# A change to a kernel

A Trainium2 kernel in raw Bass. Each change is traced through the code before it is run; then its result is given, and at the end why.

## The inputs

The reference program's inputs, by name, type and shape:

~~~text
x: float32 [6250, 256]
src: int32 [100000]
dst: int32 [100000]
edge_attr_64: float32 [100000, 64]
edge_type_6: int32 [100000]
edge_weight: float32 [100000]
node_type_3: int32 [6250]
L0_gnn_ln_g: float32 [256]
L0_gnn_ln_b: float32 [256]
L0_gnn_Wq: float32 [256, 256]
L0_gnn_bq: float32 [256]
L0_gnn_Wk: float32 [256, 256]
L0_gnn_bk: float32 [256]
L0_gnn_Wv: float32 [256, 256]
L0_gnn_bv: float32 [256]
L0_gnn_Wo: float32 [256, 256]
L0_gnn_bo: float32 [256]
L0_gnn_Wdk: float32 [256, 64]
L0_gnn_bdk: float32 [256]
L0_gnn_Wdv: float32 [256, 64]
L0_gnn_bdv: float32 [256]
L1_gnn_Wk: float32 [3, 256, 256]
L1_gnn_bk: float32 [3, 256]
L1_gnn_Wq: float32 [3, 256, 256]
L1_gnn_bq: float32 [3, 256]
L1_gnn_Wv: float32 [3, 256, 256]
L1_gnn_bv: float32 [3, 256]
L1_gnn_Wa: float32 [3, 256, 256]
L1_gnn_ba: float32 [3, 256]
L1_gnn_rel_pri: float32 [6, 4]
L1_gnn_rel_att: float32 [6, 4, 64, 64]
L1_gnn_rel_msg: float32 [6, 4, 64, 64]
L1_gnn_skip: float32 [3]
L1_gnn_ln_g: float32 [3, 256]
L1_gnn_ln_b: float32 [3, 256]
~~~

## The kernel

This version passes the check below. Parts that the changes do not touch are left out, as marked.

~~~python
from contextlib import ExitStack
import numpy as np
import concourse.bass as bass
from concourse import mybir
F32 = mybir.dt.float32
F32R = mybir.dt.float32r
BF16 = mybir.dt.bfloat16
I32 = mybir.dt.int32
ALU = mybir.AluOpType
ACT = mybir.ActivationFunctionType
AX = mybir.AxisListType.X
ds = bass.ds
P = 128
N, E, D, R = 6250, 100000, 256, 64
TYPES, RELS, HEADS = 3, 6, 4
DK = D // HEADS
HALF = D // P
# ... lines 18 to 43 left out
class Item:
    def __init__(self, i, off, unroll):
        self.i, self.off, self.unroll = i, off, unroll
    def slot(self, depth):
        return self.off % depth
    def prev(self, n=1):
        return Item(self.i, self.off - n, self.unroll)
# ... lines 51 to 59 left out
def wait(eng, sem, item, lag=0, per=1, extra=0):
    value = item.count(lag, per, extra)
    if not (isinstance(value, int) and value <= 0):
        eng.wait_ge(sem, value)
# ... lines 64 to 132 left out
        before = nc.snapshot_sems()
# ... lines 134 to 139 left out
        c.update(w1=w1, w1_loaded=w1_loaded)
# ... lines 141 to 147 left out
        c.update(w2=w2, w2_loaded=w2_loaded)
        edges_1(nc, c)
        nodes_out(nc, c)
def prepare(nc, c):
# ... lines 152 to 154 left out
    with ExitStack() as ctx:
# ... lines 156 to 218 left out
        with nc.Block() as block:
# ... lines 220 to 283 left out
            def _(dve):
# ... lines 285 to 376 left out
                for j in range(0, GROUPS, LANE_STEP):
                    some = slice(j, j + LANE_STEP)
# ... lines 379 to 396 left out
                link(dve.tensor_tensor(len_f[:], hi_f[:], lo_f, ALU.subtract))
# ... lines 398 to 401 left out
                link(dve.tensor_tensor(hi0_f[:], hi0_f[:], lo0_f[:], ALU.subtract))
# ... lines 403 to 418 left out
def nodes_0(nc, c):
# ... lines 420 to 422 left out
    with ExitStack() as ctx:
        def sb(name, shape, dt=F32):
            return ctx.enter_context(nc.sbuf_tensor(name, shape, dt))
        def ps(name, shape):
            return ctx.enter_context(nc.psum_tensor(name, shape, F32))
# ... lines 428 to 444 left out
        xnT_p = [ps(f"xnT_p{k}", [P, HALF, GROUP]) for k in range(2)]
        q_p = [ps(f"q_p{k}", [GROUP, D]) for k in range(2)]
        kv_p = [ps(f"kv_p{k}", [GROUP, 2 * D]) for k in range(2)]
# ... lines 448 to 456 left out
        qkv_summed, q_ready, kv_ready = sem("qkv0_summed"), sem("q0_ready"), sem("kv0_ready")
# ... lines 458 to 460 left out
        with nc.Block() as block:
# ... lines 462 to 494 left out
            def _(pool):
# ... lines 496 to 504 left out
                def last_part(it):
                    k = it.slot(4)
                    wait(pool, q_first, it)
                    pool.tensor_tensor(q_parts[k][0:GROUP, D:2 * D].bitcast(F32R), q[k][:], q_parts[k][0:GROUP, 0:D],
                                       ALU.subtract).then_inc(q_last, 1)
                run_stages(pool, GROUPS, ((2, residual), (7, last_part)), UN)
            @block.scalar
            def _(act):
# ... lines 513 to 541 left out
                def first_part(it):
                    k = it.slot(4)
                    wait(act, q_ready, it)
                    if not (isinstance(it.i, int) and it.index < UN):
                        act.wait_ge(q_stored[k], it.round(0) * 16)
                    act.copy(q_parts[k][0:GROUP, 0:D].bitcast(F32R), q[k][:]).then_inc(q_first, 1)
# ... lines 548 to 550 left out
            def _(dve):
# ... lines 552 to 592 left out
                def bias_q(it):
# ... lines 594 to 596 left out
                    dve.tensor_tensor(q[k][:], q_p[k % 2][:], b_qkv[0:GROUP, 0:D], ALU.add).then_inc(q_ready, 1)
# ... lines 598 to 611 left out
            def _(pe):
# ... lines 613 to 621 left out
                def project(it):
                    k = it.slot(4)
                    wait(pe, xnT_ready, it, per=HALF)
                    wait(pe, q_ready, it, 2)
                    wait(pe, kv_ready, it, 2)
                    for j in range(HALF):
                        pe.matmul(q_p[k % 2][:], xnT[k][:, j, :], w_qkv[:, j, 0:D], start=j == 0, stop=j == HALF - 1)
# ... lines 629 to 633 left out
def edges_0(nc, c):
    sem, sems = c["sem"], c["sems"]
    w0 = c["w0"]
    with ExitStack() as ctx:
        def sb(name, shape, dt=F32):
            return ctx.enter_context(nc.sbuf_tensor(name, shape, dt))
        def ps(name, shape, dt=F32):
            return ctx.enter_context(nc.psum_tensor(name, shape, dt))
# ... lines 642 to 667 left out
        gates_p = [ps(f"gates_p{t}", [P, 2 * D]) for t in range(T0)]
        qe_p = ps("qe_p", [P, T0, D])
        hotT_p = ps("hotT_p", [GROUP, T0, P], BF16)
        sum_p = ps("sum_p", [GROUP, 2, D])
# ... lines 672 to 685 left out
        with nc.Block() as block:
            @block.sync
            def _(sp):
# ... lines 689 to 699 left out
                def load(it):
# ... lines 701 to 730 left out
                    sp.reg_alu(done, 1, done, ALU.subtract)
# ... lines 732 to 762 left out
            def _(act):
                steps = chunk_steps(act, c["steps0"])
                def split_lead(it):
# ... lines 766 to 768 left out
                    act.copy(lead[k][:], feat[s][:]).then_inc(lead_ready, 1)
                def hot_out(it):
# ... lines 771 to 773 left out
                    act.copy(hotT[k][:], hotT_p[:]).then_inc(hotT_ready, 1)
# ... lines 775 to 801 left out
            def _(dve):
# ... lines 803 to 814 left out
                dve.tensor_tensor(w_rest[:], w_raw[:], w_lead[:], ALU.subtract).then_inc(w_ready, 1)
                for h in range(2):
                    row = slice(h * R + BIAS_REST, h * R + BIAS_REST + 1)
                    dve.tensor_tensor(b_rows[row, :], b_raw[row, :], b_lead[row, :], ALU.subtract).then_inc(w_ready, 1)
                steps = chunk_steps(dve, c["steps0"])
                def one_hot(it):
# ... lines 821 to 827 left out
                def same_block(it):
                    s = it.slot(U)
                    last = s if isinstance(it.i, int) and it.index == 0 else it.prev().slot(U)
# ... lines 831 to 838 left out
                def split_rest(it):
# ... lines 840 to 842 left out
                    dve.tensor_tensor(rest[k][:], feat[s][:], lead[k][:], ALU.subtract).then_inc(rest_ready, 1)
# ... lines 844 to 853 left out
                def add_total(it):
# ... lines 855 to 859 left out
                    dve.scalar_tensor_tensor(total[s][:], total[it.prev().slot(U)][:], keep[s][:],
# ... lines 861 to 876 left out
                run_chunks(dve, steps, ((2, q_times_k), (2, messages), (2, scores), (0, one_hot), (0, same_block),
                                        (0, split_rest), (2, weights), (3, add_total)))
            @block.tensor
            def _(pe):
                pe.wait_ge(w_ready, 3)
                steps = chunk_steps(pe, c["steps0"])
                def turn(it):
                    wait(pe, hot_ready, it)
                    wait(pe, hotT_ready, it, 1)
                    for t in range(T0):
                        ins = pe.transpose(hotT_p[:, t, :], hot[it.slot(4)][:, t, :], ident16[:])
                    ins.then_inc(hotT_turned, 1)
                def edge_gates(it):
                    k = it.slot(2)
                    wait(pe, rest_ready, it)
                    for pair in range(PAIR):
                        for at in (2 * pair, 2 * pair + 1):
                            if not (isinstance(it.i, int) and it.index == 0):
                                pe.wait_ge(gates_ready, it.count(2, T0, at + 1))
                        tiles = [(TILE_ORDER[2 * pair + h], slice(h * R, (h + 1) * R)) for h in range(2)]
                        for t, rows in tiles:
                            pe.matmul(gates_p[t][:], ones_r[rows, :], b_rows[rows, :], start=True, stop=False)
                        for t, rows in tiles:
                            pe.matmul(gates_p[t][:], lead[k][rows, pair, :], w_lead[rows, :], start=False, stop=False)
                        for t, rows in tiles:
                            pe.matmul(gates_p[t][:], lead[k][rows, pair, :], w_rest[rows, :], start=False, stop=False)
                        for t, rows in tiles:
                            pe.matmul(gates_p[t][:], rest[k][rows, pair, :], w_lead[rows, :],
                                      start=False, stop=True).then_inc(gates_summed, 1)
                def q_of_edges(it):
                    k, s = it.slot(2), it.slot(U)
                    wait(pe, hotT_ready, it)
                    wait(pe, qk_ready, it, 1)
                    for t in range(T0):
                        for j in range(2):
                            ins = pe.matmul(qe_p[:, t, :], hotT[k][:, t, :],
                                            q_blk[s][0:GROUP, j * D:(j + 1) * D].bitcast(F32R),
                                            start=j == 0, stop=j == 1)
                    ins.then_inc(qe_ready, 1)
                def sum_messages(it):
                    k = it.slot(2)
                    wait(pe, hot_w_ready, it)
                    wait(pe, msg_ready, it)
                    wait(pe, total_ready, it, 1)
                    for t in range(T0):
                        ins = pe.matmul(sum_p[:, k, :], hot_w[k][:, t, :], msg[k][:, t, :],
                                        start=t == 0, stop=t == T0 - 1)
                    ins.then_inc(msg_summed, 1)
                run_chunks(pe, steps, ((1, edge_gates), (3, sum_messages), (1, q_of_edges), (0, turn)))
def nodes_1(nc, c):
    sem, sems = c["sem"], c["sems"]
    w0 = c["w0"]
    UN = 4
    KINDS = TYPES * HALF
    with ExitStack() as ctx:
        def sb(name, shape, dt=F32):
            return ctx.enter_context(nc.sbuf_tensor(name, shape, dt))
        def ps(name, shape):
            return ctx.enter_context(nc.psum_tensor(name, shape, F32))
        w_o, w_raw, a_raw, prior, bias = (c["w1"][name] for name in ("w_o", "w_kvq1", "a_rel", "prior", "b_kvq1"))
        w_lead, w_rest = sb("w1_lead", [P, KINDS, 3 * D], F32R), sb("w1_rest", [P, KINDS, 3 * D], F32R)
        a_lead, a_rest = sb("a_lead", [P, HALF, RELS, P], F32R), sb("a_rest", [P, HALF, RELS, P], F32R)
        who_in = [sb(f"who_in{k}", [P, 2], I32) for k in range(UN)]
        who_out = [sb(f"who_out{k}", [P, 2], I32) for k in range(UN)]
        agg_xh = [sb(f"agg_xh{k}", [P, 2 * D]) for k in range(UN)]
        aggT = [sb(f"aggT{k}", [P, HALF, P]) for k in range(2)]
        x1h1 = [sb(f"x1h1_{k}", [P, 2 * D]) for k in range(UN)]
        x1, h1 = [t[:, 0:D] for t in x1h1], [t[:, D:2 * D] for t in x1h1]
        stat = [sb(f"stat_h1_{k}", [P, 6]) for k in range(UN)]
        mv = [sb(f"mv_h1_{k}", [P, 2]) for k in range(UN)]
        std = [sb(f"std_h1_{k}", [P, 1]) for k in range(UN)]
        rstd = [sb(f"rstd_h1_{k}", [P, 1]) for k in range(UN)]
        shift = [sb(f"shift_h1_{k}", [P, 1]) for k in range(UN)]
        hT_lead = [sb(f"hT_lead{k}", [P, HALF, P], F32R) for k in range(2)]
        hT_rest = [sb(f"hT_rest{k}", [P, HALF, P], F32R) for k in range(2)]
        kv = [sb(f"kv1{k}", [P, 2 * D]) for k in range(UN)]
        q = [sb(f"q1{k}", [P, D]) for k in range(2)]
        qT_lead = [sb(f"qT_lead{k}", [P, HALF, P], F32R) for k in range(2)]
# ... lines 955 to 967 stand in the diff
        aggT_turned, aggT_ready, out_summed = sem("aggT_turned"), sem("aggT_ready"), sem("out_summed")
        x1_ready, stat_ready, mean_ready, std_ready = sem("x1_ready"), sem("stat1"), sem("mean1"), sem("std1")
        rstd_ready, shift_ready, h1_ready = sem("rstd1"), sem("shift1"), sem("h1_ready")
        hT_turned, hT_lead_ready, hT_split = sem("hT_turned"), sem("hT_lead"), sem("hT_split")
        kv_summed, kv_ready, q_summed, q_ready = sem("kv1_summed"), sem("kv1_ready"), sem("q1_summed"), sem("q1_ready")
        qT_turned, qT_lead_ready, qT_split = sem("qT_turned"), sem("qT_lead"), sem("qT_split")
        rel_summed, rel_act, rel_dve = sem("rel_summed"), sem("rel_act"), sem("rel_dve")
        x_stored, kv_stored, rel_stored = sems("x1_stored", UN), sems("kv1_stored", UN), sems("qrel_stored", 2)
        held = sem("node1_held")
        qrel_rows = c["qrel_d"].rearrange("(n r) d -> n (r d)", r=RELS)
        def of_head(k, h):
            return qrel[k][:].rearrange("n (r h e) -> n r h e", r=RELS, h=HEADS)[:, :, h, :]
        def rounds(eng, sem_list, it, depth, per=16):
            if not (isinstance(it.i, int) and it.index < depth):
                if depth == UN:
                    eng.wait_ge(sem_list[it.slot(UN)], it.round(0) * per)
                else:
                    wait_pair(eng, sem_list, it)
        with nc.Block() as block:
            @block.sync
            def _(sp):
                def load_in(it):
                    k = it.slot(UN)
                    rows = ds(it.index * P, P)
                    rounds(sp, gathered, it, UN)
                    sp.sem_inc(held, 1)
                    sp.dma_start(who_in[k][:], c["who_d"][rows, :]).then_inc(who_in_loaded[k], 16)
                def load_out(it):
                    k = it.slot(UN)
                    rows = ds(it.index * P, P)
                    rounds(sp, kv_stored, it, UN)
                    sp.sem_inc(held, 1)
                    if not (isinstance(it.i, int) and it.index < UN):
                        wait_pair(sp, rel_stored, it.prev(2))
                        sp.sem_inc(held, 1)
                    sp.dma_start(who_out[k][:], c["who_d"][rows, :]).then_inc(who_out_loaded[k], 16)
                def store_x(it):
                    k = it.slot(UN)
                    rows = ds(it.index * P, P)
                    wait(sp, h1_ready, it)
                    sp.sem_inc(held, 1)
                    sp.dma_start(c["x1h1_d"][rows, :], x1h1[k][:]).then_inc(x_stored[k], 16)
                run_stages(sp, BATCHES, ((0, load_in), (5, store_x), (4, load_out)), UN)
                for k in range(UN):
                    sp.wait_ge(x_stored[k], 16 * len(range(k, BATCHES, UN)))
                    sp.wait_ge(kv_stored[k], 16 * len(range(k, BATCHES, UN)))
                for k in range(2):
                    sp.wait_ge(rel_stored[k], 16 * len(range(k, BATCHES, 2)))
            @block.gpsimd
            def _(pool):
                def gather(it):
                    k = it.slot(UN)
                    wait_slot(pool, who_in_loaded, it)
                    pool.sem_inc(held, 1)
                    wait(pool, x1_ready, it, UN)
                    pool.sem_inc(held, 1)
                    pool.indirect_dma_start(agg_xh[k][:], None, c["agg_xh_d"][0:NP, :],
                                            bass.IndirectOffsetOnAxis(ap=who_in[k][:, 0:1], axis=0)
                                            ).then_inc(gathered[k], 16)
                def scatter_kv(it):
                    k = it.slot(UN)
                    wait_slot(pool, who_out_loaded, it)
                    pool.sem_inc(held, 1)
                    wait(pool, kv_ready, it)
                    pool.sem_inc(held, 1)
                    pool.indirect_dma_start(c["kv1_d"], bass.IndirectOffsetOnAxis(ap=who_out[k][:, 1:2], axis=0),
                                            kv[k][:], None, bounds_check=NP - 1, oob_is_err=False
                                            ).then_inc(kv_stored[k], 16)
                def scatter_rel(it):
                    k = it.slot(2)
                    wait(pool, rel_act, it)
                    pool.sem_inc(held, 1)
                    wait(pool, rel_dve, it)
                    pool.sem_inc(held, 1)
                    pool.indirect_dma_start(qrel_rows, bass.IndirectOffsetOnAxis(ap=who_out[it.slot(UN)][:, 1:2], axis=0),
                                            qrel[k][:], None, bounds_check=NP - 1, oob_is_err=False
                                            ).then_inc(rel_stored[k], 16)
                run_stages(pool, BATCHES, ((0, gather), (6, scatter_kv), (7, scatter_rel)), UN)
            @block.scalar
            def _(act):
                act.copy(w_lead[:], w_raw[:]).then_inc(w_lead_ready, 1)
                act.wait_ge(scaled, RELS * HALF)
                act.copy(a_lead[:], a_raw[:]).then_inc(w_lead_ready, 1)
                def agg_out(it):
                    k = it.slot(2)
                    wait(act, aggT_turned, it)
                    wait(act, out_summed, it, 2)
                    act.copy(aggT[k][:], aggT_p).then_inc(aggT_ready, 1)
                def root(it):
                    k = it.slot(UN)
                    wait(act, mean_ready, it)
                    wait(act, shift_ready, it, UN)
                    act.activation(std[k][:], mv[k][:, 1:2], ACT.Sqrt, bias=c["eps"][:]).then_inc(std_ready, 1)
                def relu(it):
                    k = it.slot(UN)
                    wait(act, shift_ready, it)
                    rounds(act, x_stored, it, UN)
                    wait(act, hT_turned, it, UN)
                    act.activation(h1[k], x1[k], ACT.Relu, bias=shift[k][:], scale=rstd[k][:]).then_inc(h1_ready, 1)
                def h_lead(it):
# ... lines 1068 to 1074 stand in the diff
                    wait(act, rel_summed, it, 2, per=HEADS)
                    act.copy(qT_lead[k][:], qT_p).then_inc(qT_lead_ready, 1)
                def rel_out(it):
                    k = it.slot(2)
                    wait(act, rel_summed, it, per=HEADS)
                    rounds(act, rel_stored, it, 2)
                    for h in range(ON_ACT):
                        ins = act.copy(of_head(k, h), rel_p[h][:])
                    ins.then_inc(rel_act, 1)
                run_stages(act, BATCHES, ((3, relu), (4, h_lead), (6, q_lead), (2, root), (1, agg_out), (7, rel_out)), UN)
            @block.vector
            def _(dve):
                for r in range(RELS):
                    for a in range(HALF):
                        dve.tensor_scalar(a_raw[:, a, r, :], a_raw[:, a, r, :], prior[:, a, r:r + 1], DK ** -0.5,
                                          ALU.mult, ALU.mult).then_inc(scaled, 1)
                dve.wait_ge(w_lead_ready, 1)
                dve.tensor_tensor(w_rest[:], w_raw[:], w_lead[:], ALU.subtract).then_inc(w_ready, 1)
                dve.wait_ge(scaled, RELS * HALF)
                dve.wait_ge(w_lead_ready, 2)
                dve.tensor_tensor(a_rest[:], a_raw[:], a_lead[:], ALU.subtract).then_inc(w_ready, 1)
                kind = dve.alloc_register("bias_kind")
                def residual(it):
                    k = it.slot(UN)
                    wait(dve, out_summed, it)
                    rounds(dve, x_stored, it, UN)
                    dve.tensor_tensor(x1[k], agg_p[:, 1, :], agg_xh[k][:, D:2 * D], ALU.add).then_inc(x1_ready, 1)
                    wait(dve, x1_ready, it)
                    dve.bn_stats(stat[k][:], x1[k]).then_inc(stat_ready, 1)
                    wait(dve, stat_ready, it)
                    dve.sem_inc(held, 1)
                    wait(dve, shift_ready, it, UN)
                    dve.sem_inc(held, 1)
                    dve.bn_aggr(mv[k][:], stat[k][:]).then_inc(mean_ready, 1)
                def scale(it):
                    k = it.slot(UN)
                    wait(dve, std_ready, it)
                    wait(dve, h1_ready, it, UN)
                    dve.reciprocal(rstd[k][:], std[k][:]).then_inc(rstd_ready, 1)
                    wait(dve, rstd_ready, it)
                    dve.scalar_tensor_tensor(shift[k][:], mv[k][:, 0:1], -1.0, rstd[k][:],
                                             ALU.mult, ALU.mult).then_inc(shift_ready, 1)
                def h_rest(it):
# ... lines 1118 to 1124 stand in the diff
                    t = dve.snap(kind, min_val=0, max_val=TYPES - 1)
                    wait(dve, kv_summed, it)
                    dve.sem_inc(held, 1)
                    rounds(dve, kv_stored, it, UN)
                    dve.sem_inc(held, 1)
                    dve.tensor_tensor(kv[k][:], kv_p[:], bias[:, ds(t, 1), 0:2 * D].rearrange("p o n -> p (o n)"),
                                      ALU.add).then_inc(kv_ready, 1)
                    wait(dve, q_summed, it)
# ... lines 1133 to 1139 stand in the diff
                    k = it.slot(2)
                    wait(dve, qT_lead_ready, it)
                    wait(dve, rel_summed, it, 2, per=HEADS)
                    dve.tensor_tensor(qT_rest[k][:], qT_p, qT_lead[k][:], ALU.subtract).then_inc(qT_split, 1)
                def rel_out(it):
                    k = it.slot(2)
                    wait(dve, rel_summed, it, per=HEADS)
                    rounds(dve, rel_stored, it, 2)
                    for h in range(ON_ACT, HEADS):
                        ins = dve.tensor_copy(of_head(k, h), rel_p[h][:])
                    ins.then_inc(rel_dve, 1)
                run_stages(dve, BATCHES, ((3, scale), (2, residual), (4, h_rest), (6, q_rest), (5, kvq_out),
                                          (7, rel_out)), UN)
            @block.tensor
            def _(pe):
                kind = pe.alloc_register("weight_kind")
                def turn_agg(it):
                    k = it.slot(UN)
                    wait_slot(pe, gathered, it)
                    wait(pe, x1_ready, it, 1)
                    for j in range(HALF):
                        ins = pe.transpose(aggT_p[:, j, :], agg_xh[k][:, j * P:(j + 1) * P], c["ident"][:])
                    ins.then_inc(aggT_turned, 1)
                def out_project(it):
                    k = it.slot(2)
                    wait(pe, aggT_ready, it)
                    for j in range(HALF):
                        ins = pe.matmul(agg_p[:, 1, :], aggT[k][:, j, :], w_o[:, j, :],
                                        start=j == 0, stop=j == HALF - 1)
                    ins.then_inc(out_summed, 1)
                def turn_h(it):
                    k = it.slot(UN)
                    wait(pe, h1_ready, it)
                    wait(pe, hT_split, it, 1)
                    for j in range(HALF):
                        ins = pe.transpose(hT_p[:, j, :], h1[k][:, j * P:(j + 1) * P], c["ident"][:])
                    ins.then_inc(hT_turned, 1)
                def project(it):
                    k = it.slot(2)
                    pe.reg_load(kind, c["type_of"][0:1, ds(it.index, 1)])
                    t = pe.snap(kind, min_val=0, max_val=TYPES - 1)
                    wait(pe, hT_split, it)
                    if isinstance(it.i, int) and it.index == 0:
                        pe.wait_ge(w_ready, 2)
                    def sum_parts(dst, cols):
                        for a in range(HALF):
                            lead, rest = hT_lead[k][:, a, :], hT_rest[k][:, a, :]
                            row = ds(t * HALF + a, 1)
                            pe.matmul(dst, lead, w_lead[:, row, cols], start=a == 0, stop=False)
                            pe.matmul(dst, lead, w_rest[:, row, cols], start=False, stop=False)
                            ins = pe.matmul(dst, rest, w_lead[:, row, cols], start=False, stop=a == HALF - 1)
# ... lines 1191 to 1200 stand in the diff
                def relate(it):
                    k = it.slot(2)
                    wait(pe, qT_split, it)
                    wait(pe, rel_act, it, 1)
                    wait(pe, rel_dve, it, 1)
                    for a in range(HALF):
                        pair = [(rel_p[2 * a + b][:], slice(b * DK, (b + 1) * DK)) for b in range(2)]
                        for dst, rows in pair:
                            pe.matmul(dst, qT_lead[k][rows, a, :], a_lead[rows, a, :, rows], start=True, stop=False)
                        for dst, rows in pair:
                            pe.matmul(dst, qT_lead[k][rows, a, :], a_rest[rows, a, :, rows], start=False, stop=False)
                        for dst, rows in pair:
                            pe.matmul(dst, qT_rest[k][rows, a, :], a_lead[rows, a, :, rows],
                                      start=False, stop=True).then_inc(rel_summed, 1)
                run_stages(pe, BATCHES, ((2, out_project), (4, turn_h), (6, turn_q), (5, project), (1, turn_agg),
                                         (7, relate)), UN)
def edges_1(nc, c):
    sem, sems = c["sem"], c["sems"]
    w0 = c["w0"]
    with ExitStack() as ctx:
        def sb(name, shape, dt=F32):
            return ctx.enter_context(nc.sbuf_tensor(name, shape, dt))
        def ps(name, shape, dt=F32):
            return ctx.enter_context(nc.psum_tensor(name, shape, dt))
        LANE = 32
        spread_head = sb("spread_head", [T1 * LANE, HEADS, SEG])
        zeros = sb("edge1_zeros", [P, T1, HEADS])
        rec = [sb(f"rec1{k}", [P, T1, 4]) for k in range(U)]
        key = [sb(f"key{k}", [SEG, CH1]) for k in range(U)]
        qrel = [sb(f"qrel1{k}", [SEG, D]) for k in range(U)]
        par = [sb(f"par1{k}", [P, 3]) for k in range(U)]
        kv = [sb(f"kv1c{k}", [P, T1, 2 * D]) for k in range(U)]
        far = [sb(f"far{k}", [SEG, T1, P]) for k in range(4)]
        hot = [sb(f"hot1{k}", [P, T1, SEG]) for k in range(U)]
        hotT = [sb(f"hotT1{k}", [SEG, T1, P]) for k in range(4)]
        qk = [sb(f"qk1{k}", [P, T1, HEADS, DK]) for k in range(2)]
        lanes = [sb(f"score_lanes{k}", [P, T1, LANE]) for k in range(4)]
        score = [t[:, :, 0:HEADS] for t in lanes]
        scoreT = [sb(f"scoreT{k}", [T1 * LANE, P]) for k in range(2)]
        junk = [sb(f"masked_scores{k}", [SEG, HEADS, T1, P]) for k in range(2)]
        top = [sb(f"top{k}", [SEG, HEADS]) for k in range(U)]
        old = [sb(f"old{k}", [SEG, HEADS]) for k in range(U)]
        peak = [sb(f"peak{k}", [SEG, HEADS]) for k in range(U)]
        drop = [sb(f"drop{k}", [SEG, HEADS]) for k in range(U)]
        fade = [sb(f"fade{k}", [SEG, HEADS]) for k in range(U)]
        diff = [sb(f"diff{k}", [P, T1, HEADS]) for k in range(2)]
        capped = [sb(f"capped{k}", [P, T1, HEADS]) for k in range(2)]
        wv = [sb(f"wv{k}", [P, T1, HEADS, DK + 1]) for k in range(2)]
        faded = [sb(f"faded{k}", [SEG, HEADS, DK + 1]) for k in range(2)]
        acc = [sb(f"acc{k}", [SEG, HEADS, DK + 1]) for k in range(U)]
        qe_p = ps("qe1_p", [P, 4, D])
        score_p = ps("score_p", [SEG, T1, HEADS, P])
        scoreT_p = ps("scoreT_p", [T1 * LANE, P])
        peak_p = ps("peak_p", [P, T1, HEADS])
        sum_p = ps("sum1_p", [SEG, HEADS, DK + 1])
        const_loaded, filled = sem("edge1_consts"), sem("edge1_filled")
        loaded, gathered = sems("edge1_loaded", U), sems("kv1_gathered", U)
        far_ready, hot_ready, hotT_ready = sem("far1"), sem("hot1"), sem("hotT1")
        qe_ready, qk_ready, score_ready = sem("qe1"), sem("qk1"), sem("score1")
        score_turned, scoreT_ready, spread_ready = sem("score_turned"), sem("scoreT_ready"), sem("score_spread")
        top_ready, old_ready, peak_ready, drop_ready = sem("top_ready"), sem("old_ready"), sem("peak_ready"), sem("drop_ready")
        of_edge_ready, diff_ready, capped_ready = sem("peak_of_edge"), sem("diff_ready"), sem("capped_ready")
        weight_ready, fade_ready, wv_ready = sem("weight1"), sem("fade_ready"), sem("wv_ready")
        summed, faded_ready, acc_ready = sem("wv_summed"), sem("faded_ready"), sem("acc_ready")
        stored, held = sem("acc_stored"), sem("edge1_held")
        LOADS, FILLS = 4, U + 5
        with nc.Block() as block:
            @block.sync
            def _(sp):
                for t in range(T1):
                    sp.dma_start(spread_head[t * LANE:(t + 1) * LANE, :, :], w0["spread_head"]).then_inc(const_loaded, 16)
                steps = chunk_steps(sp, c["steps1"])
                blk, k_in, first, n, at, row, later, done = (sp.alloc_register(name + "1") for name in (
                    "blk", "k_in", "first", "n", "at", "row", "later", "done"))
                used = [sp.alloc_register(f"used1{k}") for k in range(U)]
                sp.reg_mov(blk, 0)
                sp.reg_mov(k_in, 0)
                def load(it):
# ... lines 1279 to 1310 left out
                    sp.reg_alu(done, 1, done, ALU.subtract)
# ... lines 1312 to 1326 left out
            def _(pool):
# ... lines 1328 to 1340 left out
                def fade_acc(it):
                    s, last = it.slot(U), it.prev().slot(U)
# ... lines 1343 to 1349 left out
            def _(act):
# ... lines 1351 to 1382 left out
                def scoreT_out(it):
                    wait(act, score_turned, it)
                    wait(act, spread_ready, it, 2)
                    act.copy(scoreT[it.slot(2)][:], scoreT_p[:]).then_inc(scoreT_ready, 1)
                run_chunks(act, steps, ((4, weights), (4, weigh), (2, scoreT_out), (0, distances), (0, transposed_hot),
                                        (4, fades)))
            @block.vector
            def _(dve):
                for k in range(U):
                    dve.memset(peak[k][:], 0.0)
                    dve.memset(acc[k][:], 0.0).then_inc(filled, 1)
                dve.memset(zeros[:], 0.0).then_inc(filled, 1)
                for k in range(4):
                    dve.memset(lanes[k][:], 0.0).then_inc(filled, 1)
                dve.wait_ge(filled, FILLS)
                steps = chunk_steps(dve, c["steps1"])
                def one_hot(it):
                    s = it.slot(U)
                    wait_slot(dve, loaded, it, LOADS)
                    wait(dve, summed, it, U)
                    dve.scalar_tensor_tensor(hot[s][:],
                                             c["iota"][:].rearrange("p (o n) -> p o n", o=1).to_broadcast([P, T1, SEG]),
                                             par[s][:, 1:2], rec[s][:, :, 2:3].to_broadcast([P, T1, SEG]),
                                             ALU.add, ALU.is_equal).then_inc(hot_ready, 1)
                def q_times_k(it):
                    k, s = it.slot(2), it.slot(U)
                    wait(dve, qe_ready, it)
                    wait_slot(dve, gathered, it, T1)
                    wait(dve, score_ready, it, 2)
                    dve.tensor_tensor(qk[k][:].rearrange("p t h e -> p t (h e)"), qe_p[:, 0:T1, :], kv[s][:, :, 0:D],
                                      ALU.mult).then_inc(qk_ready, 1)
                def scores(it):
                    wait(dve, qk_ready, it)
                    wait(dve, diff_ready, it, 4)
                    dve.tensor_reduce(score[it.slot(4)], qk[it.slot(2)][:], AX, ALU.add).then_inc(score_ready, 1)
                def maxima(it):
                    k, s = it.slot(2), it.slot(U)
                    wait(dve, spread_ready, it)
                    dve.sem_inc(held, 1)
                    wait(dve, far_ready, it)
                    dve.sem_inc(held, 1)
                    wait(dve, top_ready, it, 2, per=HEADS)
                    dve.sem_inc(held, 1)
                    wait(dve, peak_ready, it, U)
                    dve.sem_inc(held, 1)
                    for h in range(HEADS):
                        dve.tensor_tensor_reduce(junk[k][:, h], score_p[:, :, h, :], far[it.slot(4)][:], 1.0, -BIG,
                                                 ALU.subtract, ALU.max, top[s][:, h:h + 1]).then_inc(top_ready, 1)
                def old_peak(it):
                    s = it.slot(U)
                    wait(dve, drop_ready, it, U)
                    wait(dve, peak_ready, it, 1)
                    dve.tensor_tensor(old[s][:], peak[it.prev().slot(U)][:],
                                      par[s][0:SEG, 2:3].to_broadcast([SEG, HEADS]), ALU.add).then_inc(old_ready, 1)
                def new_peak(it):
                    s = it.slot(U)
                    wait(dve, old_ready, it)
                    wait(dve, top_ready, it, per=HEADS)
                    wait(dve, of_edge_ready, it, U)
                    dve.scalar_tensor_tensor(peak[s][:], top[s][:], FLOOR, old[s][:], ALU.max,
                                             ALU.max).then_inc(peak_ready, 1)
                def peak_drop(it):
                    s = it.slot(U)
                    wait(dve, peak_ready, it)
                    wait(dve, fade_ready, it, U)
                    dve.tensor_tensor(drop[s][:], old[s][:], peak[s][:], ALU.subtract).then_inc(drop_ready, 1)
                def below_peak(it):
                    wait(dve, of_edge_ready, it)
                    wait(dve, capped_ready, it, 2)
                    dve.tensor_tensor(diff[it.slot(2)][:], score[it.slot(4)], peak_p[:],
                                      ALU.subtract).then_inc(diff_ready, 1)
                def cap(it):
                    wait(dve, diff_ready, it)
                    wait(dve, weight_ready, it, 2)
                    dve.tensor_tensor(capped[it.slot(2)][:], diff[it.slot(2)][:], zeros[:],
                                      ALU.min).then_inc(capped_ready, 1)
                def add_acc(it):
                    wait(dve, summed, it)
                    wait(dve, faded_ready, it)
# ... lines 1462 to 1468 stand in the diff
                pe.wait_ge(filled, FILLS)
                steps = chunk_steps(pe, c["steps1"])
                def q_of_edges(it):
                    k, s = it.slot(4), it.slot(U)
                    wait(pe, hotT_ready, it)
                    wait(pe, qk_ready, it, 1)
                    for t in range(T1):
                        ins = pe.matmul(qe_p[:, t, :], hotT[k][:, t, :], qrel[s][:], start=True, stop=True)
                    ins.then_inc(qe_ready, 1)
                def turn_scores(it):
                    wait(pe, score_ready, it)
                    wait(pe, scoreT_ready, it, 1)
                    pe.transpose(scoreT_p[:], lanes[it.slot(4)][:].rearrange("p t c -> p (t c)"),
                                 c["ident"][:]).then_inc(score_turned, 1)
                def spread(it):
                    k = it.slot(2)
                    wait(pe, scoreT_ready, it)
                    wait(pe, top_ready, it, 1, per=HEADS)
                    for h in range(HEADS):
                        for t in range(T1):
                            rows = slice(t * LANE, (t + 1) * LANE)
                            ins = pe.matmul(score_p[:, t, h, :], spread_head[rows, h, :], scoreT[k][rows, :],
                                            start=True, stop=True)
                    ins.then_inc(spread_ready, 1)
                def peaks_of_edges(it):
                    k = it.slot(4)
                    wait(pe, peak_ready, it)
                    wait(pe, diff_ready, it, 1)
                    for t in range(T1):
                        ins = pe.matmul(peak_p[:, t, :], hotT[k][:, t, :], peak[it.slot(U)][:],
                                        start=True, stop=True)
                    ins.then_inc(of_edge_ready, 1)
                def sum_values(it):
                    k, s = it.slot(2), it.slot(U)
                    wait(pe, wv_ready, it)
                    wait(pe, hot_ready, it)
                    wait(pe, acc_ready, it, 1)
                    for t in range(T1):
                        ins = pe.matmul(sum_p[:], hot[s][:, t, :], wv[k][:, t].rearrange("p h e -> p (h e)"),
                                        start=t == 0, stop=t == T1 - 1)
                    ins.then_inc(summed, 1)
                run_chunks(pe, steps, ((5, sum_values), (1, q_of_edges), (2, turn_scores), (3, peaks_of_edges),
                                       (2, spread)))
def nodes_out(nc, c):
    sem, sems = c["sem"], c["sems"]
    w0 = c["w0"]
    UN = 4
    KINDS = TYPES * HALF
    ROW = HEADS * (DK + 1)
    with ExitStack() as ctx:
        def sb(name, shape, dt=F32):
            return ctx.enter_context(nc.sbuf_tensor(name, shape, dt))
        def ps(name, shape):
            return ctx.enter_context(nc.psum_tensor(name, shape, F32))
        m_rel, w_raw, typed, skip = (c["w2"][name] for name in ("m_rel", "w_a", "typed", "skip"))
        w_a = sb("w_a", [P, KINDS, D])
        gain, keep_h = sb("gain", [P, TYPES]), sb("keep_h", [P, TYPES])
        who_in = [sb(f"who_in_o{k}", [P, 2], I32) for k in range(UN)]
        who_out = [sb(f"who_out_o{k}", [P, 2], I32) for k in range(UN)]
        acc = [sb(f"acc_in{k}", [P, RELS * ROW]) for k in range(UN)]
        x1h1 = [sb(f"x1h1_o{k}", [P, 2 * D]) for k in range(UN)]
        x1, h1 = [t[:, 0:D] for t in x1h1], [t[:, D:2 * D] for t in x1h1]
        type_f, keep_b = sb("type_of_f", [1, BATCHES]), sb("keep_of_batch", [P, BATCHES])
        of_kind = sb("batch_of_kind", [P, TYPES, BATCHES])
        keep_diag = [sb(f"keep_diag{k}", [P, P]) for k in range(2)]
        b_part = [sb(f"b_a_part{j}", [P, TYPES, D], BF16) for j in range(PARTS)]
        b_rest = sb("b_a_rest", [P, TYPES, D])
        b_rows, one_rows = sb("b_a_rows", [P, TYPES, D], BF16), sb("one_rows", [P, P], BF16)
        ones_f = sb("ones_f", [1, P])
        other = [sb(f"other{k}", [P, D]) for k in range(UN)]
        mass = [sb(f"mass_o{k}", [P, RELS * HEADS]) for k in range(2)]
        inv = [sb(f"inv{k}", [P, RELS * HEADS]) for k in range(2)]
        here = [sb(f"here{k}", [P, RELS]) for k in range(2)]
        count = [sb(f"count{k}", [P, 1]) for k in range(UN)]
        most = [sb(f"count_or_one{k}", [P, 1]) for k in range(UN)]
        present = [sb(f"present{k}", [P, 1]) for k in range(UN)]
# ... lines 1545 to 1556 left out
        meanT_p = [ps(f"meanT_p{k}", [P, 2, HALF, P]) for k in range(PAIRS)]
        tT_p = ps("tT_p", [P, HALF, P])
        trans_p = [ps(f"trans_p{k}", [P, 2 * D]) for k in range(2)]
# ... lines 1560 to 1583 left out
        with nc.Block() as block:
# ... lines 1585 to 1646 left out
            def _(act):
# ... lines 1648 to 1655 left out
                def mean_out(it):
                    k = it.slot(2)
                    wait(act, tT_summed, it, 2)
                    for pair in range(PAIRS):
                        act.wait_ge(meanT_turned, it.count(1, PAIRS, pair + 1))
                        act.copy(meanT[k][:, 2 * pair:2 * pair + 2], meanT_p[pair][:]).then_inc(meanT_ready, 1)
                def sum_out(it):
# ... lines 1663 to 1665 left out
                    act.copy(tT[k][:], tT_p[:]).then_inc(tT_ready, 1)
# ... lines 1667 to 1679 left out
            def _(dve):
# ... lines 1681 to 1703 left out
                dve.tensor_tensor(b_rest[:], typed[:, :, 0:D], b_part[0][:], ALU.subtract).then_inc(bias_ready, 1)
# ... lines 1705 to 1707 left out
                dve.tensor_tensor(b_part[2][:], b_rest[:], b_part[1][:], ALU.subtract).then_inc(bias_ready, 1)
                dve.wait_ge(bias_ready, TYPES + 4)
                dve.wait_ge(rows_filled, 2)
                for j in range(PARTS):
                    row = slice(j * LANE, j * LANE + 1)
# ... lines 1713 to 1850 left out
def device_arrays(a):
# ... lines 1852 to 1858 left out
    rec[:, 0] = padded(f("src").astype(np.int32, copy=False), EP)
    rec[:, 1] = padded(f("dst").astype(np.int32, copy=False), EP, RELS * N)
    rec[:, 2] = padded(f("edge_type_6").astype(np.int32, copy=False), EP)
# ... lines 1862 to 1864 left out
    for h in range(HEADS):
        rows = slice(h % 2 * DK, h % 2 * DK + DK)
# ... lines 1867 to 1877 left out
    return {
# ... lines 1879 to 1883 left out
        "node_type": padded(f("node_type_3").astype(np.int32, copy=False), NP)[None, :],
# ... lines 1885 to 1925 left out
~~~

## The check

Each version is built for the chip and then run in the instruction-level simulator with its race detector on. The run must end, and the outputs must be finite and agree with the reference within bounds. A version can fail by a data race, a semaphore race, a deadlock, NaN or inf, wrong values, a read of memory that it has not written, or a refusal by the build. The simulator fills memory that was never written with NaN and refuses most reads of bytes that still belong to an earlier tile.

## Change 1, to the kernel above

~~~diff
--- before.py
+++ after.py
@@ -955,13 +955,13 @@
         qT_rest = [sb(f"qT_rest{k}", [P, HALF, P], F32R) for k in range(2)]
         qrel = [sb(f"qrel{k}", [P, RELS * D]) for k in range(2)]
         agg_p = ps("agg_out_p", [P, 2, D])
-        hT_p = ps("hT_p", [P, HALF, P])
+        turned_p = ps("hT_qT_p", [P, 2, HALF, P])
+        hT_p, qT_p = turned_p[:, 0], turned_p[:, 1]
         kv_p = ps("kv1_p", [P, 2 * D])
-        q_p = ps("q1_p", [P, 2, D])
+        q_p = ps("q1_p", [P, D])
         ON_ACT = 3
         rel_p = [ps(f"rel_p{h}", [P, RELS, DK]) for h in range(HEADS)]
         aggT_p = agg_p[:, 0, :].rearrange("p (a n) -> p a n", a=HALF)
-        qT_p = q_p[:, 1, :].rearrange("p (a n) -> p a n", a=HALF)
         scaled, w_lead_ready, w_ready = sem("a_rel_scaled"), sem("w1_leads"), sem("w1_split")
         who_in_loaded, who_out_loaded = sems("who_in_loaded", UN), sems("who_out_loaded", UN)
         gathered = sems("agg_xh_gathered", UN)
@@ -1068,7 +1068,7 @@
                     k = it.slot(2)
                     wait(act, hT_turned, it)
                     wait(act, q_summed, it, 2)
-                    act.copy(hT_lead[k][:], hT_p[:]).then_inc(hT_lead_ready, 1)
+                    act.copy(hT_lead[k][:], hT_p).then_inc(hT_lead_ready, 1)
                 def q_lead(it):
                     k = it.slot(2)
                     wait(act, qT_turned, it)
@@ -1118,7 +1118,7 @@
                     k = it.slot(2)
                     wait(dve, hT_lead_ready, it)
                     wait(dve, q_summed, it, 2)
-                    dve.tensor_tensor(hT_rest[k][:], hT_p[:], hT_lead[k][:], ALU.subtract).then_inc(hT_split, 1)
+                    dve.tensor_tensor(hT_rest[k][:], hT_p, hT_lead[k][:], ALU.subtract).then_inc(hT_split, 1)
                 def kvq_out(it):
                     k = it.slot(UN)
                     dve.reg_load(kind, c["type_of"][0:1, ds(it.index, 1)])
@@ -1133,7 +1133,7 @@
                     dve.sem_inc(held, 1)
                     wait(dve, qT_turned, it, 2)
                     dve.sem_inc(held, 1)
-                    dve.tensor_tensor(q[it.slot(2)][:], q_p[:, 0, :],
+                    dve.tensor_tensor(q[it.slot(2)][:], q_p[:],
                                       bias[:, ds(t, 1), 2 * D:3 * D].rearrange("p o n -> p (o n)"),
                                       ALU.add).then_inc(q_ready, 1)
                 def q_rest(it):
@@ -1191,10 +1191,11 @@
                         return ins
                     wait(pe, kv_ready, it, 1)
                     sum_parts(kv_p[:], slice(0, 2 * D)).then_inc(kv_summed, 1)
-                    wait(pe, qT_split, it, 1)
-                    sum_parts(q_p[:, 0, :], slice(2 * D, 3 * D)).then_inc(q_summed, 1)
+                    wait(pe, q_ready, it, 1)
+                    sum_parts(q_p[:], slice(2 * D, 3 * D)).then_inc(q_summed, 1)
                 def turn_q(it):
                     wait(pe, q_ready, it)
+                    wait(pe, qT_split, it, 1)
                     for j in range(HALF):
                         ins = pe.transpose(qT_p[:, j, :], q[it.slot(2)][:, j * P:(j + 1) * P], c["ident"][:])
                     ins.then_inc(qT_turned, 1)
@@ -1462,7 +1463,7 @@
                     wait(dve, stored, it, U, per=16)
                     dve.tensor_tensor(acc[it.slot(U)][:], faded[it.slot(2)][:], sum_p[:], ALU.add).then_inc(acc_ready, 1)
                 run_chunks(dve, steps, ((2, q_times_k), (3, old_peak), (4, below_peak), (2, scores), (4, cap),
-                                        (3, maxima), (5, add_acc), (3, new_peak), (0, one_hot), (3, peak_drop)))
+                                        (3, maxima), (3, new_peak), (5, add_acc), (3, peak_drop), (0, one_hot)))
             @block.tensor
             def _(pe):
                 pe.wait_ge(const_loaded, 16 * T1)
~~~

### Trace

1. The diff, in order.
 - Allocations: `turned_p` [P, 2, HALF, P] replaces `hT_p`; `hT_p` and `qT_p` become its halves. `q_p` shrinks to [P, D], and the old `qT_p` view of `q_p` goes.
 - `h_lead` (ACT) and `h_rest` (DVE): `hT_p[:]` becomes `hT_p`, now a view.
 - `kvq_out` (DVE): reads `q_p[:]`.
 - `project` (PE): the wait on `qT_split` lag 1 becomes `q_ready` lag 1; the output is `q_p[:]`.
 - `turn_q` (PE): gains `wait(pe, qT_split, it, 1)`.
 - `edges_1`, DVE stage list: (3, new_peak) moves before (5, add_acc), and (3, peak_drop) before (0, one_hot).

2. PSUM space. `agg_p` is 2·256·4 = 2048 B and `kv_p` is 2048 B. `turned_p` is 2·2·128·4 = 2048 B, exactly one bank. `q_p` is 1024 B, and the four `rel_p` are 6·64·4 = 1536 B each. With one bank for each tensor that gives 1+1+1+1+4 = 8 banks, as before (agg, hT, kv, q, four rel). The sum closes at 8. The layout fact to carry on is that `hT_p` and `qT_p` now share one bank across all 128 partitions, where each formerly lay in a different bank.

3. Operands. `turned_p[:, 0]` is [P, HALF, P], so `hT_p[:, j, :]` and the whole view have the same shapes as before. A transpose writes 128 fp32 columns inside one bank. `q_p[:]` is [P, 256], matching `slice(2 * D, 3 * D)`. All of these operands are legal. The `first_mm` of `project` no longer touches the bank of `qT_p`, and transposes accumulate nothing, so written-bits raise no issue in `turned_p`.

4. `q_p` after the wait swap. `project(i)` overwrites `q_p`, whose sole reader is `kvq_out(i-1)`, and that read ends with `q_ready` count i. The wait `wait(pe, q_ready, it, 1)` asks for that count. Closed for `q_p`.

5. `qT_p` rewritten by `turn_q`. Its readers are `q_lead(i-1)` on ACT and `q_rest(i-1)` on DVE. `q_rest` waits for `qT_lead_ready` and then raises `qT_split`; the new wait in `turn_q` asks for the count of the previous item. Its own bytes are therefore safe. `hT_p` is likewise guarded against itself by `wait(pe, hT_split, it, 1)` in `turn_h`.

6. Does anything order one half against the other? PE runs `(2, out_project), (4, turn_h), (6, turn_q), (5, project), (1, turn_agg), (7, relate)`. By stage number, step 4 has `turn_h(0)`; step 5 has `turn_h(1)`, `project(0)`; step 6 has `turn_h(2)`, `turn_q(0)`, `project(1)`. Step 6 is the first in which both halves are live.
 - `turn_h(2)` waits for `h1_ready` 3 and `hT_split` 2, writes the first half and raises `hT_turned` to 3.
 - `turn_q(0)` waits for `q_ready` 1; `qT_split` with lag 1 asks for nothing. `q_ready` 1 comes from `kvq_out(0)` in DVE step 5, ahead of `h_rest(2)` in DVE step 6. It cannot imply that `h_rest(2)` is done.
 - `h_lead(2)` on ACT waits for `hT_turned` 3 and for `q_summed` with lag 2, i.e. 1, raised by `project(0)` in PE step 5. It then reads the first half.
 So after `hT_turned` reaches 3, ACT may read `turned_p` while PE writes the second half of the same bank. No wait of `turn_q(0)` names `hT_lead_ready` or `hT_split` of item 2, and no wait of `h_lead(2)` names `qT_turned`.

7. Might an indirect chain close it? `q_ready` 1 requires `q_summed` 1, which requires `project(0)` and hence `hT_split` 1. That covers item 0 only. PE then reaches `turn_h(2)`, which needs `hT_split` 2, covering item 1. Item 2's reads of `hT_p` are the ones pending, and the first PE wait that covers them is `wait(pe, hT_split, it, 1)` in `turn_h(3)` at step 7, ahead of `wait(pe, hT_split, it)` in `project(2)` in the same step. Both come after `turn_q(0)`. The chain does not close the pair.

8. A middle trip, step 20: `turn_h(16)`, then `turn_q(14)`. `turn_q(14)` needs `q_ready` 15 (DVE step 19) and `qT_split` 14 (`q_rest(13)`, DVE step 19). Both precede `h_rest(16)` in DVE step 20. The pair `h_lead(16)` or `h_rest(16)` against `turn_q(14)` is open again. The same holds while both stages run, to the last `turn_h(BATCHES-1)` with `turn_q(BATCHES-3)`.

9. The opposite direction and the two readers. ACT runs `h_lead(2)` then `q_lead(0)`; the latter waits for `qT_turned` 1 and `rel_summed` lag 2. DVE's `h_rest(2)` waits for `hT_lead_ready` 3. So `q_lead(0)` on ACT and `h_rest(2)` on DVE can read the one bank together. Later `turn_h(3)` waits for `hT_split` 3, but `q_rest(0)` stands after `h_rest(2)` on DVE, and `project(1)` now waits only for `q_ready`, so `q_rest(0)` may still be reading as `turn_h(3)` writes.

10. Does touching disjoint columns excuse it? The Trainium skill's PSUM page says that two different engines on one bank and the same 32-partition quadrant at the same time collide, disjoint columns and pairs of reads included, and that the hardware does not arbitrate. All these accesses cover 128 partitions, so every quadrant overlaps. The former layout kept each shared bank serial: `q_p` and `qT_p` were chained through `q_ready`, `qT_turned` and `qT_split`.

11. Deadlock in `nodes_1`. `turn_q(i)` waits for `qT_split` of item i-1, raised by `q_rest(i-1)` one step earlier; `project(i)` waits for `q_ready` of item i-1, also one step earlier. `kvq_out` waits for `qT_turned` lag 2, likewise from an earlier step. No cycle appears.

12. `edges_1` order. `new_peak` needs `old_ready` and `top_ready` of its own item, from `old_peak` and `maxima`, both still earlier in the list. `peak_drop` still follows `new_peak`. `add_acc` and `one_hot` carry their own waits on `summed`, `faded_ready`, `stored` and `loaded`. `one_hot(s)` is only delayed within its step, and the printed PE consumer `sum_values` is five stages later. Every moved stage keeps its waits and needs none of those in the stage that it now precedes, so likely nothing new is unordered here.

13. Weighing. Space, shapes, own-byte reuse, the semaphore counts and the `edges_1` order all hold. What remains is one PSUM bank used by PE, ACT and DVE with no order between the halves, from step 6 on. PE issues `turn_q` straight after `turn_h`, just when `hT_turned` releases `h_lead`, so an overlap is likely to be met early and often. Values would probably stay right in separate columns, so the bank conflict is forecast as the first failure.

Verdict before the run: it fails with a data race (chance of passing: 5 in 100).

### Result

The version failed with a data race.

~~~text
PsumBankConflict: PSUM bank conflict (core 0): Activation READ(hT_qT_p) and the earlier PE WRITE(hT_qT_p) both use PSUM bank 1, partitions 0-31, and nothing orders them: the earlier instruction is PE instruction #7312 and engine Activation is only synchronized with PE instructions through #7310.
Prior Instruction I-8946 :  PE Matmult out=[dt.float32@hT_qT_p_set+384:[[512, 128], [1, 128]]] in=[dt.float32@ident_set:[[128, 128], [1, 128]], dt.float32@q10_set+128:[[256, 128], [1, 128]]] start_tensor_calc=True stop_tensor_calc=True is_transpose=True tile_size=(128, 128) tile_position=(0, 0)  update:S[qT_turned]++1
Current Instruction I-7664 : ACT TensorCopy wait:S[q1_summed]>=1 out=[dt.float32r@hT_lead0_set:[[256, 128], [1, 256]]] in=[dt.float32@hT_qT_p_set:[[512, 128], [1, 256]]]  update:S[hT_lead]++1
~~~

## Trying a fix

Step 6 found this: ACT's `hT_lead0` read, waiting on `q1_summed` >= 1, is `h_lead(2)`; PE's write from `q10` at `hT_qT_p`+384 is `turn_q(0)`. Repair must order both halves' use, including step 9's pairs; existing semaphores suffice, and no bank is spare.

~~~diff
--- before.py
+++ after.py
@@ -1172,7 +1172,9 @@
                     wait(pe, h1_ready, it)
                     wait(pe, hT_split, it, 1)
+                    wait(pe, qT_split, it, 3)
                     for j in range(HALF):
                         ins = pe.transpose(hT_p[:, j, :], h1[k][:, j * P:(j + 1) * P], c["ident"][:])
                     ins.then_inc(hT_turned, 1)
+                    wait(pe, hT_split, it)
                 def project(it):
                     k = it.slot(2)
~~~

The final `hT_split` wait puts `h_lead(i)` and `h_rest(i)` before `turn_q(i-2)`. The lag-3 `qT_split` wait puts `q_rest(i-3)` before `turn_h(i)`. Together they serialize both halves across PE, ACT and DVE. The new risk is deadlock, but `h_rest(i)` needs only `out_project(i+2)`, already issued in that PE step, and work of earlier steps. PSUM stays at 8 banks; left-out helpers and the `edges_1` order leave some doubt. Chance of passing: 88 in 100.

The patched version passed the check.

The pass bears out the cause and the forecast; the version was not run on a chip. The patch cures the fault and keeps the shared bank. "needs only `out_project(i+2)`" is inexact: `h_rest(i)` also needs `turn_h(i)` of that PE step. PE gives up running on after `turn_h` while `hT_p` is read, even at items 0 and 1, where no `turn_q` follows in the same step. The lag-1 `hT_split` wait is now redundant. Neither wait was tested alone.

## Why change 1 failed

The rule comes from the message and the Trainium skill's PSUM page: two engines may not use one bank in the same 32-partition quadrant unordered, disjoint columns included. Before the change the tensors `hT_p` and `q_p` kept the two halves in different banks.

A chip would be harmed by an overlap: the skill reports an error status and mostly wrong data for colliding reads. Not run on a chip.

The trace in hindsight. The forecast of the trace was right, and steps 6 and 7 decided it. They take item = step minus stage from `run_stages`, whose lines are left out; the message agrees with that.

Step 9 is false in "`project(1)` now waits only for `q_ready`": it also waits for `hT_split` 2 and `kv_ready` 1, though neither covers `q_rest(0)`. Its two further pairs are open as it says. In the patched version the wait on `hT_split` after the transposes of `turn_h(2)` orders `h_rest(2)` before `turn_q(0)` and so before `q_lead(0)`; the lag-3 wait on `qT_split` orders `q_rest(0)` before `turn_h(3)`.

Step 13 is false for a chip in "Values would probably stay right in separate columns": the skill says colliding readers mostly get wrong data at disjoint columns too.

The pass of the patched version leaves no checker complaint about the `edges_1` reorder.

To carry over. When two PSUM views are moved into one bank and share a 32-partition quadrant, check that each pair of accesses by different engines across the views is ordered, by a wait or by a chain of waits, and not only each view against its own reuse; waits that guard each half's bytes need not cover the accesses to the other half.
